# A change to a kernel

A Trainium2 kernel in raw Bass. Each change is traced through the code before it is run; then its result is given, and at the end why.

## The inputs

From the reference program:

~~~python
kernel_name = 'mk_prb_d1_jaxref_r8_5b982f'
~~~

The reference program's inputs, by name, type and shape:

~~~text
L0_attn_x: float32 [2, 512, 512]
L0_attn_wq_w: float32 [512, 512]
L0_attn_wq_b: float32 [512]
L0_attn_wk_w: float32 [16, 512]
L0_attn_wk_b: float32 [16]
L0_attn_wv_w: float32 [16, 512]
L0_attn_wv_b: float32 [16]
L0_attn_wo_w: float32 [512, 512]
L0_attn_wo_b: float32 [512]
L0_ffn_w_gate: float32 [8, 170, 64]
L0_ffn_w_up: float32 [8, 170, 64]
L0_ffn_w_down: float32 [8, 64, 170]
~~~

## The kernel

This version passes the check below. Parts that the changes do not touch are left out, as marked.

~~~python
import numpy as np
import concourse.bass as bass
from concourse import mybir
from contextlib import ExitStack
FP32 = mybir.dt.float32
BF16 = mybir.dt.bfloat16
FP16 = mybir.dt.float16
ALU = mybir.AluOpType
ACT = mybir.ActivationFunctionType
AX = mybir.AxisListType
P = 128
B, T, D = 2, 512, 512
TOK = B * T
NT = TOK // P
TT = T // P
DC = D // P
H, HD = 32, 16
VW = 2 * HD
J, OD, HID = 8, D // 8, 170
F = J * HID
MF = -(-F // P)
FL = F - (MF - 1) * P
GH = 4
NG = B * H // GH
GB = NG // B
GW = GH * T
NB = T // 32
PAIRS = [(0, 0), (0, 1), (0, 2), (1, 0), (1, 1), (2, 0)]
BANDS = len(PAIRS) * HD
ROWS = BANDS + 2
KV = 2 * HD
KT = P // KV
KN = TOK // KT
QSLOTS = 2
Q_BANK = 2
TAIL = 5
SLOTS = 4
BLOCKS = [(kc, t) for kc in range(TT) for t in range(kc, TT)]
NBLK = len(BLOCKS)
WIDTH = [(TT - kc) * P for kc in range(TT)]
START = [GH * sum(WIDTH[:kc]) for kc in range(TT)]
PW = GH * sum(WIDTH)
DIAG = [s for s, (kc, t) in enumerate(BLOCKS) if kc == t]
QB = 32
NQ = T // QB
UNITS = [(0, ((3, 0), (2, 8 * QB))), (0, ((4, 0), (1, 10 * QB))), (2, ((6, 0), (0, 14 * QB))), (0, ((7, 0),)), (2, ((5, 0),))]
NU = len(UNITS)
FREE = [-1, 1, 0, 2, 3]
VISITS = [(0,), (1, 2), (3, 4)]
TURN_BANKS = [7] + [4] * (NG - 1)
VISIT_AT = {0: 0, 3: 1, 6: 2}
DOWN_BANK = 7
EARLY = 2
MDT_AT = {6: (0, 3), 7: (3, 6), 8: (6, 9), 9: (9, MF)}
ROWS_AT = {10 + 2 * (len(VISITS) * g + v): (g, v) for g in range(EARLY) for v in range(len(VISITS))}
MAXIMA_EARLY = {17: 0}
BY_ACT = ((3,), (2, 3), (2, 3))
BUILT = [sum(DC - len(by) for by in BY_ACT[:w]) for w in range(4)]
BUILT_ACT = [sum(len(by) for by in BY_ACT[:w]) for w in range(4)]
DOWN_FIRST = (0, 2)
EXPANDED_AT = {2: (1, 3, 0), 3: (1, 3, 1)}
DOWN_EVEN = [{4: (0, 1), 5: (1, 2), 6: (2, 3), 8: (3, 4), 9: (4, 5)},
             {1: (5, 6), 2: (6, 7), 4: (7, 8), 5: (8, 9), 6: (9, 10), 7: (10, MF)}]
DOWN_ODD = [{0: (0, 1), 1: (1, 2), 2: (2, 3), 4: (3, 4), 5: (4, 5), 6: (5, 6), 8: (6, 7), 9: (7, 8)},
            {0: (8, 9), 1: (9, 10), 2: (10, MF)}]
DOWN_STEPS = 3 * NT // 2
DOWN_ADDED = {3 * j + a: (2 * j + b - 1, n) for j in range(NT // 2) for a, b, n in ((1, 1, 2), (3, 2, 0))}
MAXIMA_AT = 3
SUMS_AT = 3
SUMS_BANK = 6
OUT_BANK = 7
OUT_AT = {k: [(s, k - DOWN_STEPS, c) for c, s in enumerate((4, 6, 8)) if k - DOWN_STEPS < TT]
             + [(1, k - DOWN_STEPS - 1, DC - 1) for _ in range(k > DOWN_STEPS)] for k in range(DOWN_STEPS, NG + 1)}
LATE_AT = {NG - 2: [(4, 4, 0), (5, 4, 1), (6, 5, 0), (7, 5, 1), (8, 6, 0), (9, 6, 1)],
           NG - 1: [(0, 7, 0), (2, 7, 1)],
           NG: [(0, 4, 2), (2, 5, 2), (4, 6, 2), (5, 7, 2)]}
TILE_SETS = (slice(0, 2), slice(2, TT), slice(TT, NT))
LOADED = [0, 1, 2, 3, 4, 4, 5, 5]
KEEP_WARM = 5
EPS = 1e-5
WARM_UPS = 19
XS = 1024.0
HS = 0.125
MASKED = -1e30
def build(nc, x, wqT, wkvT, woT, bq, bkv, bo, wg, wu, wd, signs, bands, out):
    ctx = ExitStack()
    with ctx:
        def sb(name, shape, dt=FP32):
            return ctx.enter_context(nc.sbuf_tensor(name, shape, dt))
        def sem(name):
            return ctx.enter_context(nc.semaphore(name))
        x_sb = sb("x_sb", [P, NT, D])
        early = sb("early", [P, 2 * TT * D + F])
        xn = early[:, 0:TT * D].rearrange("p (t n) -> p t n", t=TT)
        wq_sb = early[:, TT * D:2 * TT * D].rearrange("p (c n) -> p c n", c=DC)
        neg = early[:, 2 * TT * D:2 * TT * D + F // 2].bitcast(FP16)
        tern = early[:, 2 * TT * D + F // 2:2 * TT * D + F].bitcast(FP16)
        xnT = sb("xnT", [P, DC, TOK])
        attnT = xnT
        mdT = sb("mdT", [P, MF, D], FP16)
        xhl = sb("xhl", [P, 2, DC, TOK], FP16)
        xhi, xlo = xhl[:, 0], xhl[:, 1]
        wkv_sb = sb("wkv_sb", [P, DC, KV])
        wo_sb = sb("wo_sb", [P, DC, D])
        bq_sb = sb("bq_sb", [P, DC])
        bkv_sb = sb("bkv_sb", [P, 1])
        bo_sb = sb("bo_sb", [P, D])
        signs_sb = sb("signs_sb", [P, 2, DC, J])
        bands_sb = sb("bands_sb", [BANDS, 2])
        raw = sb("raw", [P, max(3 * F, SLOTS * GW // 2)])
        qstack = raw[0:ROWS, 0:SLOTS * GW // 2].bitcast(BF16)
        mgu = sb("mgu", [P, 2, DC, F], FP16)
        mg, mu = mgu[:, 0], mgu[:, 1]
        md = sb("md", [P, DC, F], FP16)
        probs = [early[:, 0:PW], mgu[:].rearrange("p w c f -> p (w c f)").bitcast(FP32)[:, 0:PW]]
        hbuf = sb("hbuf", [P, 2, MF, TOK], FP16)
        zeros = hbuf[:, 0, 0, 0:T]
        ends = [hbuf[:, w, TAIL:MF].rearrange("p m t -> p (m t)") for w in range(2)]
        rest_words = ends[0].bitcast(FP32)
        qrest = [rest_words[:, u * T:(u + 1) * T] for u in range(6)] + [xn[:, u, :] for u in range(2)]
        qlow = ends[1].bitcast(BF16)[:, 0:4 * T].rearrange("p (s r t) -> p s r t", s=QSLOTS, r=2)
        qhigh = ends[1].bitcast(BF16)[:, 4 * T:12 * T].rearrange("p (u t) -> p u t", u=B * DC)
        kvt = sb("kvt", [P, KN])
        kfull = early[0:BANDS, 2 * D:2 * D + TOK]
        kfirst = early[0:BANDS, TT * D:TT * D + TOK // 2].bitcast(BF16)
        krest = early[0:BANDS, TT * D + TOK // 2:TT * D + TOK // 2 + TOK]
        kcast = early[0:BANDS, TT * D + 3 * TOK // 2:TT * D + 2 * TOK].bitcast(BF16)
        kstack = sb("kstack", [ROWS, TOK], BF16)
        v_sb = sb("v_sb", [P, NT, VW])
        sig = sb("sig", [P, 2, T])
        gated = sb("gated", [P, 2, T])
        hid = sb("hid", [P, 2, T])
        turned = sig
        means = gated
        stats = sb("stats", [P, NT, 6])
        mv = sb("mv", [P, NT, 2])
        vare = sb("vare", [P, NT])
        half = sb("half", [P, NT])
        spare = sb("spare", [P, 1])
        rstd = sb("rstd", [P, NT])
        wsum = sb("wsum", [P, 3])
        thr = sb("thr", [P, 3])
        nthr = sb("nthr", [P, 3])
        gscale = sb("gscale", [P, 1])
        fprod = sb("fprod", [P, 1])
        fscale = sb("fscale", [P, 1])
        ones = sb("ones", [P, P])
        identf = sb("identf", [P, P])
        ident16 = sb("ident16", [P, P], FP16)
        identb = sb("identb", [P, P], BF16)
        pick = sb("pick", [P, QB], BF16)
        maskq = sb("maskq", [P, 2 * QB], BF16)
        negm = sb("negm", [P, 2, NQ])
        mparts = sb("mparts", [P, 2, 2, NQ], BF16)
        mrows = sb("mrows", [2 * NQ, 2, P], BF16)
        rden = sb("rden", [P, 2, NB])
        ps = ctx.enter_context(nc.psum_tensor("ps", [P, 8, 512], FP32))
        q_dram = nc.dram_tensor("q_parts", [3, D, TOK], BF16, kind="Internal").ap()
        kv_dram = nc.dram_tensor("keys_values", [P, KN], FP32, kind="Internal").ap()
        m_dram = nc.dram_tensor("minus_maxima", [NG, GH, 2, T], BF16, kind="Internal").ap()
        x_ld = [sem(f"x_ld{i}") for i in range(max(LOADED) + 1)]
        wq_ld, wkv_ld, wo_ld, small_ld = sem("wq_ld"), sem("wkv_ld"), sem("wo_ld"), sem("small_ld")
        raw_ld = [sem(f"raw_ld{i}") for i in range(3)]
        filled, consts, zeros_ready = sem("filled"), sem("consts"), sem("zeros_ready")
        stats_done, mv_done, vare_ready, rstd_ready = sem("stats_done"), sem("mv_done"), sem("vare_ready"), sem("rstd_ready")
        xn_ready, xt_ready, xnT_ready, xhi_ready, xlo_ready = (sem("xn_ready"), sem("xt_ready"), sem("xnT_ready"),
                                                               sem("xhi_ready"), sem("xlo_ready"))
        xb_ready = sem("xb_ready")
        q_ready, q1_ready, qr_ready, q2_ready, q3_ready = (sem("q_ready"), sem("q1_ready"), sem("qr_ready"), sem("q2_ready"),
                                                           sem("q3_ready"))
        q_out = [sem(f"q_out{i}") for i in range(B * DC)]
        k_ready, kf_ready, k1_ready, kr_ready, kc_ready, kstack_ready = (
            sem("k_ready"), sem("kf_ready"), sem("k1_ready"), sem("kr_ready"), sem("kc_ready"), sem("kstack_ready"))
        v_ready, vsb_ready, kv_st, kfull_ld = sem("v_ready"), sem("vsb_ready"), sem("kv_st"), sem("kfull_ld")
        wsum_ready, wsum_act, total_ready, schain, scales_ready = (sem("wsum_ready"), sem("wsum_act"), sem("total_ready"),
                                                                   sem("schain"), sem("scales_ready"))
        neg_done, tern_done, built, built_act = sem("neg_done"), sem("tern_done"), sem("built"), sem("built_act")
        thr_ready, bo_ld = sem("thr_ready"), sem("bo_ld")
        gate_ready, up_ready, sig_ready, gated_ready = sem("gate_ready"), sem("up_ready"), sem("sig_ready"), sem("gated_ready")
        hid_ready, hhi_ready, hlo_ready = sem("hid_ready"), sem("hhi_ready"), sem("hlo_ready")
        mdt_ready, down_ready, down_used = sem("mdt_ready"), sem("down_ready"), sem("down_used")
        mdT_ready = [sem("mdT_ready_act"), sem("mdT_ready_dve")]
        stack_ld = [sem("stack_ld0"), sem("stack_ld1")]
        mrow_st = [sem("mrow_st0"), sem("mrow_st1")]
        mrow_ld = [sem("mrow_ld0"), sem("mrow_ld1")]
        rows_ready, rows_used, m1_ready, mparts_ready = sem("rows_ready"), sem("rows_used"), sem("m1_ready"), sem("mparts_ready")
        mt_ready, mt_read, cols_ready, exp_ready = sem("mt_ready"), sem("mt_read"), sem("cols_ready"), sem("exp_ready")
        sel_ready, pv_ready, turned_ready, rden_ready, mean_ready, attnT_ready = (
            sem("sel_ready"), sem("pv_ready"), sem("turned_ready"), sem("rden_ready"), sem("mean_ready"), sem("attnT_ready"))
        o_ready, y_ready, y_out = sem("o_ready"), sem("y_ready"), sem("y_out")
        block = ctx.enter_context(nc.Block())
        @block.sync
        def _(sp):
            x_t = x.rearrange("(n p) d -> p n d", p=P)
            def load_x(i):
                tiles = slice(LOADED.index(i), LOADED.index(i) + LOADED.count(i))
                sp.dma_start(x_sb[:, tiles, :], x_t[:, tiles, :]).then_inc(x_ld[i], 16)
            def load_raw(i, w):
                sp.dma_start(raw[:, i * F:(i + 1) * F], w).then_inc(raw_ld[i], 16)
            def store_high(u):
                b, m = u // DC, u % DC
                sp.wait_ge(q1_ready, u + 1)
                sp.dma_start(q_dram[0, m * P:(m + 1) * P, b * T:(b + 1) * T], qhigh[:, u, :]).then_inc(q_out[u], 16)
            def store_low(u):
                b, m = u // DC, u % DC
                sp.wait_ge(q2_ready, u + 1)
                sp.wait_ge(q3_ready, u + 1)
                sp.dma_start(q_dram[1:3, m * P:(m + 1) * P, b * T:(b + 1) * T].rearrange("r p t -> p r t"),
                             qlow[:, u % QSLOTS]).then_inc(q_out[u], 16)
# ... lines 210 to 222 left out
            def load_stack(g):
                sp.wait_ge(q_out[g // 2], 32)
                for r, (part, _) in enumerate(PAIRS):
                    sp.dma_start(
                        qstack[r * HD:(r + 1) * HD, (g % SLOTS) * GW:(g % SLOTS + 1) * GW].rearrange("d (h t) -> d h t", h=GH),
                        q_dram[part, (g % GB) * GH * HD:(g % GB + 1) * GH * HD, (g // GB) * T:(g // GB + 1) * T]
                        .rearrange("(h d) t -> d h t", d=HD)).then_inc(stack_ld[g % 2], 16)
            def load_maxima(g):
                sp.wait_ge(mt_read, g + 1)
                sp.dma_start(m_dram[g].rearrange("h r (s q) -> (r s) h q", q=QB),
                             mrows[:, g % 2, :].rearrange("s (h q) -> s h q", h=GH)).then_inc(mrow_st[g % 2], 16)
                sp.wait_ge(mrow_st[g % 2], 16 * (g // 2 + 1))
                sp.dma_start(qstack[BANDS:ROWS, (g % SLOTS) * GW:(g % SLOTS + 1) * GW].rearrange("r (h x) -> r h x", h=GH),
                             m_dram[g].rearrange("h r x -> r h x")).then_inc(mrow_ld[g % 2], 16)
            out_t = out.rearrange("(n p) d -> p n d", p=P)
            def store(t):
                sp.wait_ge(y_ready, t + 1)
                sp.dma_start(out_t[:, t, :], x_sb[:, t, :]).then_inc(y_out, 16)
            sp.wait_ge(kf_ready, 1)
            sp.dma_start(kv_dram, kvt[:]).then_inc(kv_st, 16)
            sp.wait_ge(kv_st, 16)
            sp.wait_ge(xt_ready, NT)
            for r in range(len(PAIRS)):
                sp.dma_start(kfull[r * HD:(r + 1) * HD, :].rearrange("e (j t) -> e j t", j=KT),
# ... lines 247 to 262 left out
            load_maxima(0)
            for k in range(NG + 1):
                if SLOTS <= k + 3 < NG:
                    sp.wait_ge(cols_ready, NBLK * k)
                    load_stack(k + 3)
                if k + 1 < NG:
                    load_maxima(k + 1)
                if k > DOWN_STEPS:
                    store(k - DOWN_STEPS - 1)
            for t in range(TT, NT):
                store(t)
            sp.wait_ge(y_out, 16 * NT)
        @block.gpsimd
        def _(pool):
# ... lines 277 to 291 left out
            def rsqrt(t):
                pool.wait_ge(vare_ready, t.stop)
                nc.gpsimd.tensor_tensor(rstd[:, t], vare[:, t], half[:, t], ALU.pow).then_inc(rstd_ready, t.stop - t.start)
            def q_third(u):
                pool.wait_ge(qr_ready, u + 1)
                pool.wait_ge(q2_ready, u + 1)
                nc.gpsimd.tensor_tensor(qlow[:, u % QSLOTS, 1, :], qrest[u], qlow[:, u % QSLOTS, 0, :],
                                        ALU.subtract).then_inc(q3_ready, 1)
# ... lines 300 to 302 left out
            def hidden_low(m, b, rows):
                n = 2 * m + b
                pool.wait_ge(hid_ready, n + 1)
                pool.wait_ge(hhi_ready, n + 1)
                cols = slice(b * T, (b + 1) * T)
                nc.gpsimd.tensor_tensor(hbuf[0:rows, 1, m, cols], hid[0:rows, b, :],
                                        hbuf[0:rows, 0, m, cols], ALU.subtract).then_inc(hlo_ready, 1)
            pool.wait_ge(xn_ready, NT)
            for m in range(MF):
                for b in range(B):
                    if B * m + b < B * DC:
                        q_third(B * m + b)
                    if m == TAIL and b == 0:
                        for u in range(B * DC):
                            pool.wait_ge(q_out[u], 32)
                    hidden_low(m, b, P if m < MF - 1 else FL)
                if 2 <= m < NT + 2:
                    nc.gpsimd.tensor_tensor(x_sb[:, m - 2, :], x_sb[:, m - 2, :], bo_sb[:], ALU.add).then_inc(xb_ready, 1)
            def zero_above(g, s):
                kc = BLOCKS[s][0]
                corner = (probs[g % 2][:, START[kc]:START[kc] + GH * WIDTH[kc]]
                          .rearrange("p (h w) -> p h w", h=GH)[:, :, 0:P])
                pool.wait_ge(exp_ready, NBLK * g + s + 1)
                nc.gpsimd.affine_select(out=corner, in_=corner, compare_op=ALU.is_ge, fill=0.0, base=0,
                                        pattern=[[0, GH], [1, P]], channel_multiplier=-1).then_inc(sel_ready, 1)
            def divide(g):
                pool.wait_ge(rden_ready, g + 1)
                if g >= 4:
                    pool.wait_ge(attnT_ready, g // 2 - 1)
                src = turned[:, g % 2, :].rearrange("p (n r) -> p n r", n=NB)[:, :, 0:HD]
                dst = means[:, g // 2 % 2, :].rearrange("p (n r) -> p n r", n=NB)[:, :, g % 2 * HD:(g % 2 + 1) * HD]
                nc.gpsimd.tensor_tensor(dst, src, rden[:, g % 2, :].unsqueeze(2).to_broadcast([P, NB, HD]),
                                        ALU.mult).then_inc(mean_ready, 1)
            for k in range(NG + 1):
                if k < NG:
                    zero_above(k, DIAG[0])
                    zero_above(k, DIAG[1])
                if k:
                    divide(k - 1)
                if k < NG:
                    zero_above(k, DIAG[2])
                    zero_above(k, DIAG[3])
        @block.scalar
        def _(act):
# ... lines 347 to 353 left out
            def q_first(u):
                act.wait_ge(q_ready, u + 1)
                nc.scalar.activation(qhigh[:, u, :], ps[:, Q_BANK + u % DC, :], ACT.Identity,
                                     bias=bq_sb[:, u % DC:u % DC + 1]).then_inc(q1_ready, 1)
            def q_second(u):
                act.wait_ge(qr_ready, u + 1)
                if u >= QSLOTS:
                    act.wait_ge(q_out[u - QSLOTS], 32)
                nc.scalar.activation(qlow[:, u % QSLOTS, 0, :], qrest[u], ACT.Copy).then_inc(q2_ready, 1)
            def kv_full():
                act.wait_ge(k_ready, 1)
                nc.scalar.activation(kvt[:], ps[:, 6, 0:KN], ACT.Identity, bias=bkv_sb[:, 0:1]).then_inc(kf_ready, 1)
            def k_first():
                act.wait_ge(kfull_ld, 16 * len(PAIRS))
                act.wait_ge(q_ready, B * DC)
                nc.scalar.activation(kfirst, kfull, ACT.Copy).then_inc(k1_ready, 1)
            def k_cast():
                act.wait_ge(kr_ready, 1)
                nc.scalar.activation(kcast, krest, ACT.Copy).then_inc(kc_ready, 1)
            def turned_x(n):
                act.wait_ge(xt_ready, n + 1)
                src = ps[:, n % 2, :].rearrange("p (c q) -> p c q", c=DC)
                nc.scalar.activation(xnT[:, :, n * P:(n + 1) * P], src, ACT.Copy).then_inc(xnT_ready, 1)
            def x_high(b):
                t = slice(b * T, (b + 1) * T)
                act.wait_ge(xnT_ready, (b + 1) * TT)
                for c in range(DC):
                    nc.scalar.activation(xhi[:, c, t], xnT[:, c, t], ACT.Copy, scale=XS).then_inc(xhi_ready, 1)
            def down_sum():
                act.wait_ge(raw_ld[2], 16)
                nc.scalar.activation(md[:, 0, :], raw[:, 2 * F:3 * F], ACT.Abs, accum_out=wsum[:, 2:3]).then_inc(wsum_act, 1)
            def expand(c, kind, dst, ks):
                for k in ks:
                    j = (2 * c) ^ k
                    last = nc.scalar.activation(dst[:, c, k * HID:(k + 1) * HID], tern[:, j * HID:(j + 1) * HID], ACT.Copy,
                                                scale=signs_sb[:, kind, c, k:k + 1])
                if ks[-1] == J - 1:
                    last.then_inc(built_act, 1)
            def expand_down(n):
                if n in EXPANDED_AT:
                    _, c, part = EXPANDED_AT[n]
                    expand(c, 1, md, range(part * J // 2, (part + 1) * J // 2))
# ... lines 396 to 401 left out
            q_first(2)
            for n in range(TT, NT):
                turned_x(n)
            down_sum()
# ... lines 406 to 419 left out
            def sigmoid(m, b, rows):
                n = 2 * m + b
                act.wait_ge(gate_ready, n + 1)
                nc.scalar.activation(sig[0:rows, b, :], ps[0:rows, 2 * b, :], ACT.Sigmoid,
                                     scale=gscale[0:rows, 0:1]).then_inc(sig_ready, 1)
            def hidden_high(m, b, rows):
                n = 2 * m + b
                cols = slice(b * T, (b + 1) * T)
                act.wait_ge(hid_ready, n + 1)
                nc.scalar.activation(hbuf[0:rows, 0, m, cols], hid[0:rows, b, :],
                                     ACT.Copy).then_inc(hhi_ready, 1)
# ... lines 431 to 438 left out
            def copy_down(m):
                rows = P if m < MF - 1 else FL
                act.wait_ge(mdt_ready, m + 1)
                nc.scalar.activation(mdT[0:rows, m, :], ps[0:rows, 4 + m % 4, 0:D // 2].bitcast(FP16),
                                     ACT.Copy).then_inc(mdT_ready[0], 1)
            for m in range(1, MF):
                if m == TAIL:
                    act.wait_ge(q3_ready, B * DC)
                for b in range(B):
                    rows = P if m < MF - 1 else FL
                    sigmoid(m, b, rows)
                    if m == MF - 1 and b == B - 1:
                        act.wait_ge(filled, 9)
                        nc.scalar.activation(spare[:], ones[:, 0:1], ACT.Exp)
# ... lines 453 to 457 left out
                    hidden_high(m, b, rows)
                    for a in range(*MDT_AT.get(B * m + b, (0, 0))):
                        if a % 2 == 0:
                            copy_down(a)
            def exponent(g, s):
                kc, t = BLOCKS[s]
                dst = (probs[g % 2][:, START[kc]:START[kc] + GH * WIDTH[kc]]
                       .rearrange("p (h w) -> p h w", h=GH)[:, :, (t - kc) * P:(t - kc + 1) * P])
                act.wait_ge(cols_ready, NBLK * g + s + 1)
                if s == 0 and g >= 2:
                    act.wait_ge(pv_ready, g - 1)
                nc.scalar.activation(dst, ps[:, 4 + s % 2, :].rearrange("p (h q) -> p h q", h=GH), ACT.Exp,
                                     scale=float(HD) ** -0.5).then_inc(exp_ready, 1)
            act.wait_ge(built, BUILT[3])
            act.wait_ge(up_ready, 2 * MF)
            for k in range(NG):
                for s in range(NBLK):
                    exponent(k, s)
        @block.vector
        def _(dve):
            def statistics(t):
                for n in range(t.start, t.stop):
                    dve.wait_ge(x_ld[LOADED[n]], 16)
                    nc.vector.bn_stats(stats[:, n, :], x_sb[:, n, :]).then_inc(stats_done, 1)
                for n in range(t.start, t.stop):
                    dve.wait_ge(stats_done, n + 1)
                    nc.vector.bn_aggr(mv[:, n, :], stats[:, n, :]).then_inc(mv_done, 1)
                dve.wait_ge(mv_done, t.stop)
                nc.vector.tensor_scalar(vare[:, t], mv[:, t, 1], EPS, None, ALU.add).then_inc(vare_ready, t.stop - t.start)
            def normalise(t):
                dve.wait_ge(rstd_ready, t.stop)
                for n in range(t.start, t.stop):
                    if n >= TT:
                        dve.wait_ge(xt_ready, n - TT + 1)
                    nc.vector.tensor_scalar(xn[:, n % TT, :], x_sb[:, n, :], mv[:, n, 0:1], rstd[:, n:n + 1],
                                            ALU.subtract, ALU.mult).then_inc(xn_ready, 1)
            def x_low(b):
                dve.wait_ge(xnT_ready, (b + 1) * TT)
                dve.wait_ge(xhi_ready, (b + 1) * DC)
                t = slice(b * T, (b + 1) * T)
                for c in range(DC):
                    last = nc.vector.scalar_tensor_tensor(out=xlo[:, c, t], in0=xnT[:, c, t], scalar=XS,
                                                          in1=xhi[:, c, t], op0=ALU.mult, op1=ALU.subtract)
                last.then_inc(xlo_ready, 1)
            def q_rest(u):
                dve.wait_ge(q1_ready, u + 1)
                nc.vector.scalar_tensor_tensor(out=qrest[u], in0=ps[:, Q_BANK + u % DC, :], scalar=bq_sb[:, u % DC:u % DC + 1],
                                               in1=qhigh[:, u, :], op0=ALU.add, op1=ALU.subtract).then_inc(qr_ready, 1)
            def k_rest():
                dve.wait_ge(k1_ready, 1)
                nc.vector.scalar_tensor_tensor(out=krest, in0=kfirst, scalar=bands_sb[:, 0:1], in1=kfull,
                                               op0=ALU.mult, op1=ALU.add).then_inc(kr_ready, 1)
            def k_stack():
                dve.wait_ge(kc_ready, 1)
                nc.vector.scalar_tensor_tensor(out=kstack[0:BANDS, :], in0=kcast, scalar=bands_sb[:, 1:2], in1=krest,
                                               op0=ALU.mult, op1=ALU.add).then_inc(kstack_ready, 1)
            def v_copy():
                dve.wait_ge(v_ready, 1)
                nc.vector.tensor_copy(v_sb[:].rearrange("p (j i) e -> p j i e", j=KT)[:, :, :, 0:HD],
                                      ps[:, 4, 0:KN].rearrange("p (i j e) -> p j i e", j=KT, e=KV)[:, :, :, HD:KV]).then_inc(vsb_ready, 1)
            def negatives(w):
                if w:
                    dve.wait_ge(built, BUILT[w])
                    dve.wait_ge(built_act, BUILT_ACT[w])
                nc.vector.tensor_scalar(neg[:], raw[:, w * F:(w + 1) * F], nthr[:, w:w + 1], None,
                                        ALU.is_lt).then_inc(neg_done, 1)
            def ternary(w):
                dve.wait_ge(neg_done, w + 1)
                nc.vector.scalar_tensor_tensor(out=tern[:], in0=raw[:, w * F:(w + 1) * F], scalar=thr[:, w:w + 1], in1=neg[:],
                                               op0=ALU.is_gt, op1=ALU.subtract).then_inc(tern_done, 1)
                dve.wait_ge(tern_done, w + 1)
            def expand(c, kind, dst, ks=range(J)):
                for k in ks:
                    j = (2 * c) ^ k
                    last = nc.vector.tensor_scalar(dst[:, c, k * HID:(k + 1) * HID], tern[:, j * HID:(j + 1) * HID],
                                                   signs_sb[:, kind, c, k:k + 1], None, ALU.mult)
                if ks[-1] == J - 1:
                    last.then_inc(built, 1)
# ... lines 536 to 540 left out
            def raw_sum(w):
                dve.wait_ge(raw_ld[w], 16)
                nc.vector.tensor_reduce(wsum[:, w:w + 1], raw[:, w * F:(w + 1) * F], axis=AX.X, op=ALU.add,
                                        apply_absolute_value=True).then_inc(wsum_ready, 1)
            def thresholds(w, bank, col):
                nc.vector.tensor_scalar(nthr[:, w], ps[:, bank, col], -0.5 / (2 * F * OD), None, ALU.mult).then_inc(thr_ready, 1)
                nc.vector.tensor_scalar(thr[:, w], ps[:, bank, col], 0.5 / (2 * F * OD), None, ALU.mult).then_inc(thr_ready, 1)
            def scales():
                nc.vector.tensor_scalar(gscale[:], thr[:, 0:1], 2.0 / XS, None, ALU.mult).then_inc(schain, 1)
                nc.vector.tensor_scalar(fprod[:], thr[:, 0:1], thr[:, 1:2], 8.0 / HS, ALU.mult, ALU.mult).then_inc(schain, 1)
                dve.wait_ge(schain, 2)
                nc.vector.tensor_scalar(fscale[:], fprod[:], thr[:, 2:3], None, ALU.mult).then_inc(scales_ready, 1)
# ... lines 553 to 571 left out
            x_low(0)
            q_rest(4)
            expand(0, 0, mu)
            expand(1, 0, mu)
            q_rest(5)
            dve.wait_ge(total_ready, 2)
            thresholds(slice(2, 3), 0, slice(0, 1))
            dve.wait_ge(thr_ready, 4)
            scales()
            x_low(1)
            q_rest(6)
            negatives(2)
            ternary(2)
            q_rest(7)
            expand(DOWN_FIRST[0], 1, md)
            def hidden(m, b, rows, first=False):
                n = 2 * m + b
                dve.wait_ge(sig_ready, n + 1)
                nc.vector.scalar_tensor_tensor(out=gated[0:rows, b, :], in0=ps[0:rows, 2 * b, :], scalar=HS / (XS * XS),
                                               in1=sig[0:rows, b, :], op0=ALU.mult, op1=ALU.mult).then_inc(gated_ready, 1)
                dve.wait_ge(gated_ready, n + 1)
                dve.wait_ge(up_ready, n + 1)
                if not first:
                    dve.wait_ge(hlo_ready, n - 1)
                nc.vector.tensor_tensor(hid[0:rows, b, :], ps[0:rows, 2 * b + 1, :], gated[0:rows, b, :],
                                        ALU.mult).then_inc(hid_ready, 1)
            hidden(0, 0, P, first=True)
            hidden(0, 1, P, first=True)
            def copy_down(m):
                dve.wait_ge(mdt_ready, m + 1)
                nc.vector.tensor_copy(mdT[:, m, :], ps[:, 4 + m % 4, 0:D // 2].bitcast(FP16)).then_inc(mdT_ready[1], 1)
            def add_down(tile):
                dve.wait_ge(down_ready, tile + 1)
                row = x_sb[:, tile, :]
                nc.vector.scalar_tensor_tensor(out=row, in0=ps[:, DOWN_BANK, :], scalar=fscale[:, 0:1], in1=row,
                                               op0=ALU.mult, op1=ALU.add).then_inc(down_used, 1)
            def add_output(t):
                dve.wait_ge(o_ready, t + 1)
                bank = OUT_BANK if t < TT else t - TT
                nc.vector.tensor_tensor(x_sb[:, t, :], ps[:, bank, :], x_sb[:, t, :], ALU.add).then_inc(y_ready, 1)
            def maxima(g, n):
                dve.wait_ge(rows_ready, NU * g + n + 1)
                first, blocks = UNITS[n]
                bank = 4 * (g < EARLY) + first
                for a, col in blocks:
                    keys = 2 * QB * (a + 1)
                    last = nc.vector.tensor_reduce(negm[:, g % 2, 2 * a:2 * a + 2], ps[:, bank:bank + 2, col:col + keys],
                                                   axis=AX.X, op=ALU.max, negate=True)
                last.then_inc(rows_used, 1)
            def split_maxima(g):
                dve.wait_ge(rows_used, NU * (g + 1))
                if g >= 2:
                    dve.wait_ge(mt_ready, g - 1)
                flat = negm[:, g % 2]
                nc.vector.tensor_copy(mparts[:, g % 2, 0, :], flat).then_inc(m1_ready, 1)
                dve.wait_ge(m1_ready, g + 1)
                nc.vector.tensor_tensor(mparts[:, g % 2, 1, :], flat, mparts[:, g % 2, 0, :],
                                        ALU.subtract).then_inc(mparts_ready, 1)
            def copy_maxima(g):
                dve.wait_ge(mt_ready, g + 1)
                if g >= 2:
                    dve.wait_ge(mrow_st[g % 2], 16 * (g // 2))
                nc.vector.tensor_copy(mrows[:, g % 2, :], ps[0:2 * NQ, TURN_BANKS[g], 0:P // 2].bitcast(BF16)).then_inc(mt_read, 1)
            def turn_sums(g):
                dve.wait_ge(pv_ready, g + 1)
                if g >= 2:
                    dve.wait_ge(mean_ready, g - 1)
                nc.vector.transpose(turned[:, g % 2, :], ps[:, SUMS_BANK, :]).then_inc(turned_ready, 1)
                dve.wait_ge(turned_ready, g + 1)
                nc.vector.reciprocal(rden[:, g % 2, :],
                                     turned[:, g % 2, :].rearrange("p (n r) -> p n r", n=NB)[:, :, HD]).then_inc(rden_ready, 1)
            def turn_means(u):
                dve.wait_ge(mean_ready, 2 * u + 2)
                nc.vector.transpose(attnT[:, u % DC, u // DC * T:(u // DC + 1) * T], means[:, u % 2, :]).then_inc(attnT_ready, 1)
            for m in range(1, MF):
                for b in range(B):
                    hidden(m, b, P if m < MF - 1 else FL)
                    if B * m + b == 2:
                        v_copy()
                        k_rest()
                    if B * m + b == 5:
                        k_stack()
                    if B * m + b in EXPANDED_AT:
                        c, _, part = EXPANDED_AT[B * m + b]
                        expand(c, 1, md, range(part * J // 2, (part + 1) * J // 2))
                    for a in range(*MDT_AT.get(B * m + b, (0, 0))):
                        if a % 2:
                            copy_down(a)
                    if B * m + b in ROWS_AT:
                        g, v = ROWS_AT[B * m + b]
                        for n in VISITS[v]:
                            maxima(g, n)
                        if v == len(VISITS) - 1:
                            split_maxima(g)
                    if B * m + b in MAXIMA_EARLY:
                        copy_maxima(MAXIMA_EARLY[B * m + b])
            dve.wait_ge(xb_ready, NT)
            dve.wait_ge(q_ready, B * DC)
            dve.wait_ge(k_ready, 1)
            dve.wait_ge(xhi_ready, B * DC)
            for k in range(NG + 1):
                rows, down_added = k + EARLY < NG, DOWN_ADDED.get(k)
                if rows:
                    maxima(k + EARLY, 0)
                if down_added and down_added[1] == 0:
                    add_down(down_added[0])
                if k > DOWN_STEPS:
                    add_output(k - DOWN_STEPS - 1)
                if k + 1 < NG:
                    copy_maxima(k + 1)
                if rows:
                    maxima(k + EARLY, 1)
                    maxima(k + EARLY, 2)
                if k:
                    turn_sums(k - 1)
                if rows:
                    maxima(k + EARLY, 3)
                    maxima(k + EARLY, 4)
                if down_added and down_added[1]:
                    add_down(down_added[0])
                if rows:
                    split_maxima(k + EARLY)
                if k and k % 2 == 0:
                    turn_means(k // 2 - 1)
            for t in range(TT, NT):
                add_output(t)
        @block.tensor
        def _(pe):
            pe.wait_ge(zeros_ready, 1)
            for _ in range(WARM_UPS):
                nc.tensor.matmul(ps[:, 7, :], zeros[:, 0:P], zeros, start=True, stop=True)
            pe.wait_ge(consts, 5)
            def transposes(n):
                pe.wait_ge(xn_ready, n + 1)
                if n >= 2:
                    pe.wait_ge(xnT_ready, n - 1)
                for c in range(DC):
                    last = nc.tensor.transpose(ps[:, n % 2, c * P:(c + 1) * P], xn[:, n % TT, c * P:(c + 1) * P], identf[:])
                last.then_inc(xt_ready, 1)
            def project_q(u):
                b, m = u // DC, u % DC
                if b:
                    pe.wait_ge(q1_ready, m + 1)
                    pe.wait_ge(qr_ready, m + 1)
                for c in range(DC):
                    last = nc.tensor.matmul(ps[:, Q_BANK + m, :], wq_sb[:, c, m * P:(m + 1) * P], xnT[:, c, b * T:(b + 1) * T],
                                            start=c == 0, stop=c == DC - 1)
                last.then_inc(q_ready, 1)
            def project_kv():
                for c in range(DC):
                    for j in range(KT):
                        last = nc.tensor.matmul(ps[j * KV:(j + 1) * KV, 6, 0:KN], wkv_sb[:, c, :], xnT[:, c, j * KN:(j + 1) * KN],
                                                start=c == 0, stop=c == DC - 1)
                last.then_inc(k_ready, 1)
            def transpose_v():
                for i in range(KN // P):
                    last = nc.tensor.transpose(ps[:, 4, i * P:(i + 1) * P], kvt[:, i * P:(i + 1) * P], identf[:])
                last.then_inc(v_ready, 1)
            def keep_warm():
                for _ in range(KEEP_WARM):
                    nc.tensor.matmul(ps[:, 7, :], zeros[:, 0:P], zeros, start=True, stop=True)
            for n in range(TT):
                transposes(n)
                if n % 2:
                    keep_warm()
            pe.wait_ge(xnT_ready, TT)
            pe.wait_ge(wq_ld, 16)
            project_q(0)
            pe.wait_ge(wsum_ready, 2)
            nc.tensor.matmul(ps[:, 7, 0:2], ones[:], wsum[:, 0:2], start=True, stop=True).then_inc(total_ready, 1)
            project_q(1)
            project_q(2)
            for n in range(TT, NT):
                transposes(n)
            project_q(3)
            pe.wait_ge(xnT_ready, NT)
            project_q(4)
            pe.wait_ge(wsum_act, 1)
            nc.tensor.matmul(ps[:, 0, 0:1], ones[:], wsum[:, 2:3], start=True, stop=True).then_inc(total_ready, 1)
            for u in range(5, B * DC):
                project_q(u)
            pe.wait_ge(wkv_ld, 16)
            pe.wait_ge(thr_ready, 2)
            project_kv()
            def hidden(m, b, rows, first=False):
                n = 2 * m + b
                t = slice(b * T, (b + 1) * T)
                if first:
                    pe.wait_ge(xlo_ready, b + 1)
                    if b:
                        pe.wait_ge(q1_ready, DC + 2)
                        pe.wait_ge(qr_ready, DC + 2)
                    else:
                        pe.wait_ge(thr_ready, 4)
                else:
                    pe.wait_ge(hid_ready, n - 1)
                for w, bank, ready in ((mg, 2 * b, gate_ready), (mu, 2 * b + 1, up_ready)):
                    if first:
                        pe.wait_ge(built, BUILT[bank % 2 + 1])
                        if BY_ACT[bank % 2]:
                            pe.wait_ge(built_act, BUILT_ACT[bank % 2 + 1])
                    for c in range(DC):
                        for h, xh in enumerate((xhi, xlo)):
                            last = nc.tensor.matmul(ps[0:rows, bank, :], w[:, c, m * P:m * P + rows], xh[:, c, t],
                                                    start=c == 0 and h == 0, stop=c == DC - 1 and h == 1)
                    last.then_inc(ready, 1)
            def transpose_down(m):
                rows = P if m < MF - 1 else FL
                if m == 0:
                    pe.wait_ge(built, BUILT[3])
                    pe.wait_ge(built_act, BUILT_ACT[3])
                    pe.wait_ge(q1_ready, B * DC)
                    pe.wait_ge(qr_ready, B * DC)
                    pe.wait_ge(vsb_ready, 1)
                if m >= 4:
                    pe.wait_ge(mdT_ready[m % 2], (m - 4) // 2 + 1)
                for c in range(DC):
                    last = nc.tensor.transpose(ps[0:rows, 4 + m % 4, c * P // 2:(c + 1) * P // 2].bitcast(FP16),
                                               md[:, c, m * P:m * P + rows], ident16[:])
                last.then_inc(mdt_ready, 1)
            def down(tile, first, end):
                if first == 0 and tile:
                    pe.wait_ge(down_used, tile)
                elif first == 0:
                    pe.wait_ge(rows_used, NU * EARLY)
                    pe.wait_ge(hlo_ready, 2 * MF)
                    pe.wait_ge(hhi_ready, 2 * MF)
                for m in range(first, end):
                    rows = P if m < MF - 1 else FL
                    for h in range(2):
                        last = nc.tensor.matmul(ps[:, DOWN_BANK, :], hbuf[0:rows, h, m, tile * P:(tile + 1) * P], mdT[0:rows, m, :],
                                                start=m == 0 and h == 0, stop=m == MF - 1 and h == 1, skip_group_check=True)
                if end == MF:
                    last.then_inc(down_ready, 1)
            def scores_by_row(g, n):
                if g == 0 and n == 0:
                    pe.wait_ge(kstack_ready, 1)
                    pe.wait_ge(mdT_ready[0], -(-MF // 2))
                    pe.wait_ge(mdT_ready[1], MF // 2)
                if g == EARLY and n == 0:
                    pe.wait_ge(hid_ready, 2 * MF)
                if n == 0:
                    pe.wait_ge(stack_ld[g % 2], 16 * len(PAIRS) * (g // 2 + 1))
                if NU * g + FREE[n] > 0:
                    pe.wait_ge(rows_used, NU * g + FREE[n])
                if g == 1 and n == 2:
                    pe.wait_ge(mt_read, 1)
                first, blocks = UNITS[n]
                bank = 4 * (g < EARLY) + first
                for a, col in blocks:
                    end = col + 2 * QB * (a + 1)
                    for odd in range(2):
                        for h in range(GH):
                            nc.tensor.matmul(ps[h * QB:(h + 1) * QB, bank + odd, end - (2 - odd) * QB:end], pick[:],
                                             maskq[:, 0:(2 - odd) * QB], start=col == 0, stop=False, skip_group_check=True)
                for a, col in blocks:
                    for odd in range(2):
                        keys = QB * (2 * a + odd + 1)
                        for h in range(GH):
                            at_q = (g % SLOTS) * GW + h * T + keys - QB
                            last = nc.tensor.matmul(ps[h * QB:(h + 1) * QB, bank + odd, col:col + keys], qstack[0:BANDS, at_q:at_q + QB],
                                                    kstack[0:BANDS, (g // GB) * T:(g // GB) * T + keys],
                                                    start=False, stop=True, skip_group_check=True)
                last.then_inc(rows_ready, 1)
            def turn_maxima(g):
                pe.wait_ge(mparts_ready, g + 1)
                if g:
                    pe.wait_ge(exp_ready, NBLK * (g - 1) + MAXIMA_AT)
                else:
                    pe.wait_ge(rows_used, NU)
                nc.tensor.transpose(ps[0:2 * NQ, TURN_BANKS[g], 0:P // 2].bitcast(BF16),
                                    mparts[:, g % 2].rearrange("p a s -> p (a s)"), identb[:]).then_inc(mt_ready, 1)
            def scores_by_column(g, s):
                kc, t = BLOCKS[s]
                if g == 0 and s == 0:
                    pe.wait_ge(rows_used, NU * EARLY)
                if s == 0:
                    pe.wait_ge(mrow_ld[g % 2], 16 * (g // 2 + 1))
                if g or s >= 2:
                    pe.wait_ge(exp_ready, NBLK * g + s - 1)
                if s == MAXIMA_AT + 1 and g + 1 < NG:
                    pe.wait_ge(mt_read, g + 2)
                at_k = (g // GB) * T + kc * P
                qs = qstack[:, (g % SLOTS) * GW:(g % SLOTS + 1) * GW].rearrange("r (h q) -> r h q", h=GH)
                nc.tensor.matmul(ps[:, 4 + s % 2, :].rearrange("p (h q) -> p h q", h=GH), kstack[:, at_k:at_k + P],
                                 qs[:, :, t * P:(t + 1) * P], start=True, stop=True).then_inc(cols_ready, 1)
            def weighted_sums(g):
                pe.wait_ge(exp_ready, NBLK * (g + 1))
                pe.wait_ge(sel_ready, len(DIAG) * (g + 1))
                if g:
                    pe.wait_ge(turned_ready, g)
                for kc in range(TT):
                    for h in range(GH):
                        at = START[kc] + h * WIDTH[kc]
                        last = nc.tensor.matmul(ps[h * VW:(h + 1) * VW, SUMS_BANK, kc * P:T], v_sb[:, g // GB * TT + kc, :],
                                                probs[g % 2][:, at:at + WIDTH[kc]], start=kc == 0, stop=kc == TT - 1,
                                                skip_group_check=True)
                last.then_inc(pv_ready, 1)
            def project_out(t, c):
                bank = OUT_BANK if t < TT else t - TT
                if c == 0:
                    pe.wait_ge(wo_ld, 16)
                    if t == 0:
                        pe.wait_ge(down_used, NT)
                    elif t < TT:
                        pe.wait_ge(y_ready, t)
                    elif t == TT:
                        pe.wait_ge(rows_used, NU * NG)
                        pe.wait_ge(mt_read, NG)
                pe.wait_ge(attnT_ready, t // TT * DC + c + 1)
                last = nc.tensor.matmul(ps[:, bank, :], attnT[:, c, t * P:(t + 1) * P], wo_sb[:, c, :],
                                        start=c == 0, stop=c == DC - 1, skip_group_check=True)
                if c == DC - 1:
                    last.then_inc(o_ready, 1)
            for b in range(B):
                hidden(0, b, P, first=True)
            pe.wait_ge(kf_ready, 1)
            pe.wait_ge(q1_ready, DC + 3)
            pe.wait_ge(qr_ready, DC + 3)
            transpose_v()
            for m in range(1, MF):
                for b in range(B):
                    hidden(m, b, P if m < MF - 1 else FL)
                    for a in range(*MDT_AT.get(B * m + b, (0, 0))):
                        transpose_down(a)
                    if B * m + b in ROWS_AT:
                        g, v = ROWS_AT[B * m + b]
                        for n in VISITS[v]:
                            scores_by_row(g, n)
                    if B * m + b in MAXIMA_EARLY:
                        turn_maxima(MAXIMA_EARLY[B * m + b])
            for k in range(NG + 1):
                for s in range(NBLK):
                    if k < NG:
                        scores_by_column(k, s)
                    if k + EARLY < NG and s in VISIT_AT:
                        for n in VISITS[VISIT_AT[s]]:
                            scores_by_row(k + EARLY, n)
                    if k + 1 < NG and s == MAXIMA_AT:
                        turn_maxima(k + 1)
                    if k and s == SUMS_AT:
                        weighted_sums(k - 1)
                    j, phase = k // 3, k % 3
                    if j < NT // 2 and phase < 2 and s in DOWN_EVEN[phase]:
                        down(2 * j, *DOWN_EVEN[phase][s])
                    if j < NT // 2 and phase == 2 and s in DOWN_ODD[0]:
                        down(2 * j + 1, *DOWN_ODD[0][s])
                    if 0 < j <= NT // 2 and phase == 0 and s in DOWN_ODD[1]:
                        down(2 * j - 1, *DOWN_ODD[1][s])
                    for at, t, c in OUT_AT.get(k, []) + LATE_AT.get(k, []):
                        if at == s:
                            project_out(t, c)
            for t in range(TT, NT):
                project_out(t, DC - 1)
def octonion_signs():
    s = np.zeros((J, J, J), np.float32)
    s[0, 0, 0] = 1.0
    for i in range(1, J):
        s[0, i, i] = s[i, 0, i] = 1.0
        s[i, i, 0] = -1.0
    for a, b, c in [(1, 2, 3), (1, 4, 5), (1, 7, 6), (2, 4, 6), (2, 5, 7), (3, 4, 7), (3, 6, 5)]:
        for p, q, r in ((a, b, c), (b, c, a), (c, a, b)):
            s[p, q, r], s[q, p, r] = 1.0, -1.0
    return s
def slots(w, component_last):
    w = w.transpose(0, 2, 1) if component_last else w
    halves = [w[[j ^ h for j in range(J)]].transpose(1, 0, 2).reshape(OD, F) for h in range(2)]
    return np.ascontiguousarray(np.concatenate(halves, 0))
def kernel(**inputs):
    import concourse.bacc as bacc
    from concourse.bass_utils import run_bass_kernel_spmd
    a = {k.replace("L0_", ""): np.asarray(v) for k, v in inputs.items()}
    s = octonion_signs()
    signs = np.zeros((P, 2, DC, J), np.float32)
    for c in range(DC):
        for h in range(2):
            for k in range(J):
                rows = slice(h * OD, (h + 1) * OD)
                i = 2 * c + h
                signs[rows, 0, c, k] = s[i ^ k, i, k]
                signs[rows, 1, c, k] = s[i ^ k, k, i]
    bands = np.zeros((BANDS, 2), np.float32)
    for r, (_, part) in enumerate(PAIRS):
        bands[r * HD:(r + 1) * HD, 0:part] = -1.0
    arrays = {
        "x": a["attn_x"].reshape(TOK, D),
        "wqT": a["attn_wq_w"].T,
        "wkvT": np.concatenate([a["attn_wk_w"].T, a["attn_wv_w"].T], 1),
        "woT": a["attn_wo_w"].T.reshape(DC, 2, GH, HD, D).transpose(0, 2, 1, 3, 4).reshape(D, D),
        "bq": a["attn_wq_b"].reshape(DC, P).T,
        "bkv": np.concatenate([a["attn_wk_b"], a["attn_wv_b"]] * KT).reshape(P, 1),
        "bo": a["attn_wo_b"],
        "wg": slots(a["ffn_w_gate"], True),
        "wu": slots(a["ffn_w_up"], True),
        "wd": slots(a["ffn_w_down"], False),
        "signs": signs.reshape(P, 2 * DC * J),
        "bands": bands,
    }
    arrays = {k: np.ascontiguousarray(v) for k, v in arrays.items()}
    nc = bacc.Bacc("TRN2", target_bir_lowering=False, num_devices=1)
    args = [nc.dram_tensor(k, v.shape, mybir.dt.from_np(v.dtype), kind="ExternalInput").ap() for k, v in arrays.items()]
    out = nc.dram_tensor("out", (TOK, D), FP32, kind="ExternalOutput").ap()
    build(nc, *args, out)
    r = run_bass_kernel_spmd(nc, [arrays], core_ids=[0])
    return r.results[0]["out"].reshape(a["attn_x"].shape)
~~~

## The check

Each version is built for the chip and then run in the instruction-level simulator with its race detector on. The run must end, and the outputs must be finite and agree with the reference within bounds. A version can fail by a data race, a semaphore race, a deadlock, NaN or inf, wrong values, a read of memory that it has not written, or a refusal by the build. The simulator fills memory that was never written with NaN and refuses most reads of bytes that still belong to an earlier tile. The race detector takes semaphore waits and drains, with what follows from them, as order. Queue order serves between TensorE's matmuls and transposes, except in the row-tile case below; on another engine it does not order a compute instruction's write after an earlier compute instruction's read, whatever the distance. It also counts as data races, when nothing orders them, two engines on one PSUM bank and 32-partition quadrant, reads included; two matmuls from different row tiles of one tiling mode into one bank and quadrant; and two Pool instructions in which different Q7 cores both read or both write the same 16 partitions, the cores being counted from each operand's start partition. A wait on an engine's compute instruction covers its earlier compute instructions. Most reads of SBUF or PSUM bytes last written under another tensor's name are refused, padding included.

## Change 1, to the kernel above

~~~diff
--- before.py
+++ after.py
@@ -48,7 +48,7 @@
 FREE = [-1, 1, 0, 2, 3]
 VISITS = [(0,), (1, 2), (3, 4)]
 TURN_BANKS = [7] + [4] * (NG - 1)
-VISIT_AT = {0: 0, 3: 1, 6: 2}
+VISIT_AT = [{2: 0, 4: 1, 7: 2}] + [{0: 0, 3: 1, 6: 2}] * (NG - 1)
 DOWN_BANK = 7
 EARLY = 2
 MDT_AT = {6: (0, 3), 7: (3, 6), 8: (6, 9), 9: (9, MF)}
@@ -59,20 +59,23 @@
 BUILT_ACT = [sum(len(by) for by in BY_ACT[:w]) for w in range(4)]
 DOWN_FIRST = (0, 2)
 EXPANDED_AT = {2: (1, 3, 0), 3: (1, 3, 1)}
-DOWN_EVEN = [{4: (0, 1), 5: (1, 2), 6: (2, 3), 8: (3, 4), 9: (4, 5)},
-             {1: (5, 6), 2: (6, 7), 4: (7, 8), 5: (8, 9), 6: (9, 10), 7: (10, MF)}]
-DOWN_ODD = [{0: (0, 1), 1: (1, 2), 2: (2, 3), 4: (3, 4), 5: (4, 5), 6: (5, 6), 8: (6, 7), 9: (7, 8)},
-            {0: (8, 9), 1: (9, 10), 2: (10, MF)}]
+EVEN_AT = [(0, 4), (0, 5), (0, 7), (0, 8), (0, 9), (1, 0), (1, 1), (1, 2), (1, 4), (1, 5), (1, 5)]
+ODD_AT = [(1, 7), (1, 8), (1, 9), (2, 1), (2, 2), (2, 4), (2, 5), (2, 7), (2, 8), (2, 9), (3, 1)]
+DOWN_AT = {}
+for j in range(NT // 2):
+    for odd, places in enumerate((EVEN_AT, ODD_AT)):
+        for m, (step, s) in enumerate(places):
+            DOWN_AT.setdefault((3 * j + step, s), []).append((2 * j + odd, m))
 DOWN_STEPS = 3 * NT // 2
 DOWN_ADDED = {3 * j + a: (2 * j + b - 1, n) for j in range(NT // 2) for a, b, n in ((1, 1, 2), (3, 2, 0))}
 MAXIMA_AT = 3
 SUMS_AT = 3
 SUMS_BANK = 6
 OUT_BANK = 7
-OUT_AT = {k: [(s, k - DOWN_STEPS, c) for c, s in enumerate((4, 6, 8)) if k - DOWN_STEPS < TT]
+OUT_AT = {k: [(s, k - DOWN_STEPS, c) for c, s in enumerate((4, 7, 9) if k < NG - 2 else (4, 6, 8)) if k - DOWN_STEPS < TT]
              + [(1, k - DOWN_STEPS - 1, DC - 1) for _ in range(k > DOWN_STEPS)] for k in range(DOWN_STEPS, NG + 1)}
-LATE_AT = {NG - 2: [(4, 4, 0), (5, 4, 1), (6, 5, 0), (7, 5, 1), (8, 6, 0), (9, 6, 1)],
-           NG - 1: [(0, 7, 0), (2, 7, 1)],
+LATE_AT = {NG - 2: [(2, 4, 0), (5, 5, 0), (7, 6, 0), (9, 7, 0)],
+           NG - 1: [(0, 4, 1), (2, 5, 1), (5, 6, 1), (7, 7, 1)],
            NG: [(0, 4, 2), (2, 5, 2), (4, 6, 2), (5, 7, 2)]}
 TILE_SETS = (slice(0, 2), slice(2, TT), slice(TT, NT))
 LOADED = [0, 1, 2, 3, 4, 4, 5, 5]
@@ -684,11 +687,11 @@
                     maxima(k + EARLY, 2)
                 if k:
                     turn_sums(k - 1)
+                if down_added and down_added[1]:
+                    add_down(down_added[0])
                 if rows:
                     maxima(k + EARLY, 3)
                     maxima(k + EARLY, 4)
-                if down_added and down_added[1]:
-                    add_down(down_added[0])
                 if rows:
                     split_maxima(k + EARLY)
                 if k and k % 2 == 0:
@@ -877,7 +880,6 @@
                         pe.wait_ge(y_ready, t)
                     elif t == TT:
                         pe.wait_ge(rows_used, NU * NG)
-                        pe.wait_ge(mt_read, NG)
                 pe.wait_ge(attnT_ready, t // TT * DC + c + 1)
                 last = nc.tensor.matmul(ps[:, bank, :], attnT[:, c, t * P:(t + 1) * P], wo_sb[:, c, :],
                                         start=c == 0, stop=c == DC - 1, skip_group_check=True)
@@ -904,20 +906,15 @@
                 for s in range(NBLK):
                     if k < NG:
                         scores_by_column(k, s)
-                    if k + EARLY < NG and s in VISIT_AT:
-                        for n in VISITS[VISIT_AT[s]]:
+                    if k + EARLY < NG and s in VISIT_AT[k]:
+                        for n in VISITS[VISIT_AT[k][s]]:
                             scores_by_row(k + EARLY, n)
                     if k + 1 < NG and s == MAXIMA_AT:
                         turn_maxima(k + 1)
                     if k and s == SUMS_AT:
                         weighted_sums(k - 1)
-                    j, phase = k // 3, k % 3
-                    if j < NT // 2 and phase < 2 and s in DOWN_EVEN[phase]:
-                        down(2 * j, *DOWN_EVEN[phase][s])
-                    if j < NT // 2 and phase == 2 and s in DOWN_ODD[0]:
-                        down(2 * j + 1, *DOWN_ODD[0][s])
-                    if 0 < j <= NT // 2 and phase == 0 and s in DOWN_ODD[1]:
-                        down(2 * j - 1, *DOWN_ODD[1][s])
+                    for tile, m in DOWN_AT.get((k, s), []):
+                        down(tile, m, m + 1)
                     for at, t, c in OUT_AT.get(k, []) + LATE_AT.get(k, []):
                         if at == s:
                             project_out(t, c)
~~~

### Trace

1. The diff, in order.
- `VISIT_AT` becomes a list of 16 dicts. Entry 0 is `{2: 0, 4: 1, 7: 2}`; the rest keep the old places. It decides when `scores_by_row` uses banks 0 to 3.
- `DOWN_EVEN`/`DOWN_ODD` become `DOWN_AT`: bank 7, `down_ready`, `down_used`.
- `OUT_AT`: for k below 14 the places are (4, 7, 9). Bank 7.
- `LATE_AT`: new places for tiles 4 to 7, banks 0 to 3.
- VectorE: `add_down` with n=2 moves ahead of maxima units 3 and 4.
- `project_out` loses `pe.wait_ge(mt_read, NG)`.
- The TensorE loop uses `VISIT_AT[k]` and `down(tile, m, m + 1)`.

2. Constants: NG=16, NU=5, NBLK=10, MF=11, NT=8, TT=4, DOWN_STEPS=12. Is `VISIT_AT[k]` ever out of range? k reaches 16, but `k + EARLY < NG` is tested first, so k is at most 13. The module loop leaves globals `j`, `odd`, `places`, `m`, `step` and `s`; the printed functions bind their own. No build fault here.

3. Step k=0: does the later visit break an order or form a cycle? Row unit (2,0) now comes at s=2, waiting `hid_ready` 22 and `rows_used` 9. VectorE runs maxima(2,0), then copy_maxima(1), which needs turn_maxima(1), issued at s=3. `scores_by_column(0,4)` waits `mt_read` 2, which copy_maxima(1) supplies; its predecessor maxima(2,0) needs only s=2. At s=4, units 1 and 2 wait `rows_used` 11 and 10; at s=7, units 3 and 4 wait 12 and 13. VectorE gives these from maxima 0, 1 and 2 with nothing blocking between. No cycle.

4. Did anything rely on the `hid_ready` wait preceding columns (0,0) and (0,1)? They write banks 4 and 5. The last bank readers there are early maxima and `copy_down`; `rows_used` 10 at s=0 and both `mdT_ready` waits in `scores_by_row(0,0)` cover them. The exponents then write `probs[0]`, words 0 to 5119 of `early`, over, among others, `xn`, `krest`, `neg` and part of `tern`. VectorE's tern reads are covered by ACT's wait on `built`; ACT's own reads by PE's `built_act` wait before `cols_ready`; `krest` by `kstack_ready`; Pool's `qrest` by ACT's `q3_ready` wait. hidden(10,1) touches hid, gated and banks 2 and 3, not `early`. `probs[1]` over `mgu` is covered by ACT's `up_ready` 22. This closes.

5. Banks 0 to 3 at k=0: unit 0 writes banks 0 and 1 after `hid_ready` 22, the last VectorE read of banks 0 to 3 by hidden. ACT's sigmoid reads are ordered through `sig_ready` before it. This order stays in front of the first row write.

6. `DOWN_AT` expanded. Tile 0: m=0..4 at (0,4),(0,5),(0,7),(0,8),(0,9); m=5..10 at (1,0),(1,1),(1,2),(1,4),(1,5),(1,5). Tile 1: (1,7),(1,8),(1,9),(2,1),(2,2),(2,4),(2,5),(2,7),(2,8),(2,9),(3,1). Tile 2 begins at (3,4). Each list has 11 entries, and the shared key (1,5) appends m=9 before m=10. The last is tile 7 m=10 at (12,1). Tiles never overlap in bank 7; `start` comes only at m=0 and `down_ready` only at m=10.

7. Is the first write to bank 7 at (0,4) after copy_maxima(0), which reads bank 7? Column (0,4), issued just before, waits `mt_read` 2. The m=0 call also waits `hlo_ready` and `hhi_ready` 22, so hbuf is complete.

8. The moved `add_down`, k=1: VectorE does maxima(3,0), copy_maxima(2), maxima(3,1), (3,2), turn_sums(0), then waits `down_ready` 1. PE raises that at (1,5). Before it, PE needs at s=3 `rows_used` 16, at s=4 `mt_read` 3, and turn_sums(0) needs weighted_sums(0) at s=3: all earlier. At s=6 PE needs `rows_used` 17 and 18, from maxima(3,1) and (3,2), before `add_down`. At (1,7) tile 1 waits `down_used` 1, given with no need of PE past (1,5). It therefore cannot lock.
Middle trip k=4: tile 2 ends at (4,5), tile 3 starts at (4,7) on `down_used` 3; turn_sums(3) wants `mean_ready` 2, from Pool's divide(1) in its step 2. Last such trip k=10 has the same shape with tile 6.

9. Keys 3, 6, 9 and 12 (n=0): at k=3 `add_down(1)` follows maxima(5,0), whose rows are issued at (3,0) with `rows_used` 24 from maxima(4,3) in step 2. `down_ready` 2 comes at (3,1). Tile 2 at (3,4) waits `down_used` 2. At k=12 tile 7 ends at (12,1), and project_out(0,0) at (12,4) waits `down_used` 8.

10. The output in bank 7: tile 0 uses (12,4),(12,7),(12,9),(13,1); tile 1 begins (13,4) with `y_ready` 1. Tile 1 closes at (14,1), tile 2 at (15,1), tile 3 at (16,1). VectorE's add_output(0) at k=13 comes after maxima(15,0), row-issued at (13,0). Each next tile waits `y_ready` t, so bank 7 is read before being restarted.

11. Late tiles: tile 4 c=0 is at (14,2), then 5, 6 and 7 at (14,5),(14,7),(14,9); c=1 at k=15, c=2 at k=16, c=3 afterwards. Each tile gets all four chunks once, c=0 first. Attention waits are 5, 6, 7 and 8, from turn_means(4) at k=10, (5) at 12, (6) at 14 and (7) at 16, each available. turn_means(7) depends on weighted_sums(15) at (16,3), ahead of the final c=3 calls. `o_ready` still rises in tile order.

12. Removed `mt_read` 16: did it guard a bank? copy_maxima(15) reads bank 4 (`TURN_BANKS`), while tiles 4 to 7 write banks 0 to 3. The last readers there are maxima(15,*), covered by `rows_used` 80, whose last unit's rows are issued at (13,6). Turn_maxima(15) is only issued at (14,3), so tile 4's wait at (14,2) no longer names anything later. Column (14,4) still waits `mt_read` 16 before reusing bank 4.

13. Row-tile conflicts: `down` m=10 has 80 contraction rows, but in the same bank it meets only matmuls starting at partition 0, as before in kind; no new bank pairing arises. Stack slots: load_stack(k+3) waits `cols_ready` 10k, and rows k+2 were loaded one sync step earlier; the later visit at k=0 reads slot 2, overwritten first by group 6 after `cols_ready` 30, past those rows.

14. Weighing: the riskiest new access is tile 4's write to bank 0 at (14,2) with one wait fewer; `pe.wait_ge(rows_used, NU * NG)` closes it. The riskiest blocking point is `add_down` before maxima 3 and 4, closed by `down_ready` coming at s=5. No fault was found, so the forecast is that it passes.

Verdict before the run: it passes the check (chance of passing: 93 in 100).

### Result

The version passed the check.

## Why change 1 passed

A near version deadlocked:

~~~text
DeadlockException: Deadlock detected!
simulate(): machine quiescent with 13 timeline(s) still parked — deadlock:
  Core 0: PE waits for DVE, DVE waits for PE.
  Core 0: PE is stuck at I-5534 (EventSemaphore, just before kernel.py:885): mt_read (Sem183) is 15 and must be >= 16. DVE I-1951 (TensorCopy, kernel.py:637) would add 1, but comes 1 instruction after I-1950, where DVE is stuck.
  Core 0: DVE is stuck at I-1950 (EventSemaphore, just before kernel.py:637): mt_ready (Sem182) is 15 and must be >= 16. PE I-5540 (Matmult, kernel.py:845) would add 1, but comes 4 instructions after I-5534, where PE is stuck.
  Core 0: PL is stuck at I-615 (TensorScalarAffineSelect, kernel.py:329
~~~

From that version to this one:

~~~diff
--- before.py
+++ after.py
@@ -881,5 +881,4 @@
                     elif t == TT:
                         pe.wait_ge(rows_used, NU * NG)
-                        pe.wait_ge(mt_read, NG)
                 pe.wait_ge(attnT_ready, t // TT * DC + c + 1)
                 last = nc.tensor.matmul(ps[:, bank, :], attnT[:, c, t * P:(t + 1) * P], wo_sb[:, c, :],
~~~

The move that could most easily have locked is `project_out(4, 0)` at step 14, s=2, one place before `turn_maxima(15)` at s=3. TensorE runs in order. With the call still waiting on `mt_read` 16, it would need `copy_maxima(15)`, which needs `mt_ready` 16 from `turn_maxima(15)`, queued behind it.

The near version differs only by `pe.wait_ge(mt_read, NG)`. Its message shows exactly this: PE stuck with `mt_read` at 15, DVE stuck with `mt_ready` at 15, and the Matmult that would add 1 four instructions after PE's wait.

Dropping the line opens no race. `TURN_BANKS` puts every turn after the first in bank 4, and `bank = OUT_BANK if t < TT else t - TT` puts tiles 4 to 7 in banks 0 to 3. The last VectorE reads there belong to `maxima(15, ...)`, and `pe.wait_ge(rows_used, NU * NG)` waits for all 80. Bank 4 keeps its own guard: column block (14, 4) waits for `mt_read` 16, after the turn is issued.

The deciding rule comes from the code and message: a wait must not precede, on its own in-order queue, the instruction its increment depends on. In the kernel before the change, tile 4 began at s=4, after that turn, so the wait could be met.

On a chip. No chip run of this version is shown, and a pass in the simulator leaves that open.

The trace in hindsight. The forecast was right. Step 12 decided it: it matched bank 4 against banks 0 to 3, kept `rows_used` 80 as the guard, and noticed that `turn_maxima(15)` comes at (14,3), after tile 4's start. It did not say that keeping the removed wait would deadlock. Step 3 is false in "with nothing blocking between": `copy_maxima(1)` stands between maxima(2,0) and (2,1) and waits for `mt_ready` 2, given by the turn issued at s=3, so there is still no cycle. Step 4 names the wrong columns: in the loop `scores_by_column(k, s)` comes before the row visit of the same s, so the `hid_ready` wait never preceded column (0,0), and the columns that lost it are (0,1) and (0,2). Its cover by `rows_used` 10 and the `mdT_ready` waits holds for those as well. The pass settles, for the simulator, the doubts about the moved `add_down` and the later visit at k=0. Step 13's "loaded one sync step earlier" holds only from k=2: `SLOTS <= k + 3` keeps groups 2 and 3 out of the printed loop, so their loads are in left-out lines, and what orders them before their rows is the `stack_ld` wait in `scores_by_row`.

To carry over. When a matmul is moved earlier in an unrolled TensorE order, check each wait it carries against the instructions now behind it on that queue, and drop such a wait only where nothing the matmul touches still needs it: here the banks are disjoint, and another wait covers the last readers of banks 0 to 3.
